# A change to a kernel

A Trainium2 kernel in raw Bass. Each change is traced through the code before it is run; then its result is given, and at the end why.

## The inputs

The reference program's inputs, by name, type and shape:

~~~text
x: float32 [32, 256, 256]
ctx_1024: float32 [32, 77, 256]
g_xattn: float32 [2]
g_ffn: float32 [2]
L0_xattn_Wq: float32 [256, 256]
L0_xattn_bq: float32 [256]
L0_xattn_Wkv: float32 [512, 256]
L0_xattn_bkv: float32 [512]
L0_xattn_Wo: float32 [256, 256]
L0_xattn_bo: float32 [256]
L0_ffn_w_freq_real: float32 [256, 256]
L0_ffn_w_freq_imag: float32 [256, 256]
L0_ffn_bias: float32 [256]
L1_xattn_wq: float32 [256, 256]
L1_xattn_wk: float32 [256, 256]
L1_xattn_wv: float32 [256, 256]
L1_xattn_wo: float32 [256, 256]
L1_xattn_rel_bias: float32 [32, 16]
L1_ffn_gate_w: float32 [8, 256]
L1_ffn_w_up: float32 [8, 512, 256]
L1_ffn_w_down: float32 [8, 256, 512]
L1_ffn_expert_bias: float32 [8]
~~~

## The kernel

This version passes the check below. Parts that the changes do not touch are left out, as marked.

~~~python
import math
from contextlib import ExitStack, contextmanager
import numpy as np
import concourse.bass as bass
from concourse import mybir
F32, F32R, BF16 = mybir.dt.float32, mybir.dt.float32r, mybir.dt.bfloat16
U32, I32 = mybir.dt.uint32, mybir.dt.int32
ALU, ACT, AX = mybir.AluOpType, mybir.ActivationFunctionType, mybir.AxisListType
P = 128
B, T, D = 32, 256, 256
S = 77
H, DH = 16, 16
G, HG = 2, 8
NC, NK = T // P, D // P
S0, S1 = 64, S - 64
NJ = HG // 2
MAIN, REST = HG * S0, HG * S1
KEYS = MAIN + REST
VW = DH + 1
GV = HG * VW
E, HID = 8, 512
# ... lines 22 to 31 stand in the diff
TURNS = ("t0", "a0", "t1", "t2", "a1", "t3")
def buckets(distance):
    nb, most = 16, 128
    rp = np.abs(distance)
    exact = nb // 2
    ratio = np.log(np.maximum(rp, 1).astype(np.float32) / np.float32(exact))
    large = exact + (ratio / np.float32(math.log(most / exact)) * np.float32(nb - exact)).astype(np.int32)
    return (distance > 0) * nb + np.where(rp < exact, rp, np.minimum(large, nb - 1))
def constants():
    p = np.arange(P)
    ident = np.eye(P)
    head_of_dim = p[:, None] // DH == np.arange(HG)
    head_of_rest = p[:, None] // S1 == np.arange(HG)
# ... lines 45 to 48 left out
    before = p[:, None] < p[None, :]
    k = np.arange(LINE)
    hot = np.zeros((32, LINE))
    hot[buckets(S - 1 - k), k] = 1
    a = 2 * np.pi * (np.outer(np.arange(D), np.arange(D)) % D) / D
    f = np.float32
    return {
        "c_ident": ident.astype(f), "c_head_of_dim": head_of_dim.astype(f), "c_head_of_rest": head_of_rest.astype(f),
        "c_expand": expand.astype(f), "c_before": before.astype(f), "c_hot": hot.astype(f),
        "c_cos": np.cos(a).astype(f), "c_sin": np.sin(a).astype(f),
    }
WQ0, WK0, WO0, WQ1, WK1, WO1, WF, WV0, WV1 = range(9)
# ... lines 61 to 67 stand in the diff
    part2 = ExitStack()
    def sbuf(ctx, name, shape, dt=F32):
        return ctx.enter_context(nc.sbuf_tensor(name, shape, dt))
    with keep:
        sems = {}
        def sem(name):
            if name not in sems:
                sems[name] = keep.enter_context(nc.semaphore(name))
            return sems[name]
        bank = [keep.enter_context(nc.psum_tensor(f"bank{i}", [P, 512], F32)) for i in range(5, 8)]
        sc = keep.enter_context(nc.psum_tensor("scores", [P, 5, 512], F32))
        bankA, bankB, bankC = bank
        ident = sbuf(keep, "ident", [P, P])
        run = sbuf(keep, "run", [P, E])
        token_id = sbuf(keep, "token_id", [P, NC])
        gates = sbuf(keep, "gates", [P, 4])
        first_row = sbuf(keep, "first_row", [P, E])
        tile_table = sbuf(keep, "tile_table", [1, 2 * NT], I32)
        sb1 = lambda name, shape, dt=F32: sbuf(part1, name, shape, dt)
# ... lines 87 to 142 left out
        score = sb1("score", [P, NC, E])
        biased = sb1("biased", [P, NC, E])
        top = sb1("top", [P, NC, E])
        top_i = sb1("top_i", [P, NC, E], U32)
        top_f = sb1("top_f", [P, NC, 2])
        hot = sb1("hot", [P, 2, NC, E])
        hot_s = sb1("hot_s", [P, 2, NC, E])
        weight = [sb1(f"weight{u}", [P, 2, NC]) for u in range(2)]
        hot_sum = sb1("hot_sum", [P, NC, E], BF16)
        place_e = sb1("place_e", [P, NC, E])
        hot_p = sb1("hot_p", [P, 2, NC, E])
        place_f = sb1("place_f", [P, 2, NC])
# ... lines 155 to 162 stand in the diff
        tiles_f = sb1("tiles_f", [P, E])
        until = sb1("until", [P, E])
        shift = sb1("shift", [P, E])
        step_of = sb1("step_of", [P, E])
        tile_no, rows_f, expert_f, past = (xn[0][:].rearrange("p c d -> p (c d)")[0:1, NT:2 * NT], xn[0][:].rearrange("p c d -> p (c d)")[0:1, 0:NT], xn[1][:].rearrange("p c d -> p (c d)")[0:1, 0:NT],
                                  xn[1][:].rearrange("p c d -> p (c d)")[0:1, NT:2 * NT])
        zero_rows = sb1("zero_rows", [P, ROW])
        wf_gate = sb1("wf_gate", [P, 1])
        mark_act = sb1("mark_act", [P, 1])
        mark_dve = sb1("mark_dve", [P, 1])
        fft_in = pr[0][:].rearrange("p g j t -> p (g j t)").rearrange("p (n k d) -> p n k d", n=4, k=NK)
        w_raw = {w: pr[1][:].rearrange("p g j t -> p (g j t)").rearrange("p (n k d) -> p n k d", n=4, k=NK)[:, n]
                 for n, w in enumerate((WQ0, WK0, WO0, WV0))}
        w_raw |= {w: t[:] for w, t in ((WQ1, x[0]), (WK1, x[1]), (WO1, xn[0]), (WV1, xn[1]))}
        WEIGHTS = ((WQ0, "wq0_t"), (WK0, "wk0_t"), (WO0, "wo0_t"), (WV0, "wv0_t"),
                   (WQ1, "L1_xattn_wq"), (WK1, "L1_xattn_wk"), (WO1, "L1_xattn_wo"), (WV1, "L1_xattn_wv"))
        rflat = [r[:].rearrange("p j c d -> p (j c d)") for r in routed]
        fft_neg, fft_ut = (rflat[0][:, n * 512:(n + 1) * 512].rearrange("p (k d) -> p k d", k=NK) for n in range(2))
        fft_vt, wf_full = (rflat[1][:, n * 512:(n + 1) * 512].rearrange("p (k d) -> p k d", k=NK) for n in range(2))
        before_f = x_end[:, 0, 0:P]
        bias_f = pr[0][:].rearrange("p g j t -> p (g j) t")
        bias_rest_f = pr_rest[0][:]
# ... lines 185 to 190 left out
        bank_ht = (sc[:, 4], bankC[:])
        SMALL = 16 * 16
        TABLES = 16 * (2 + HG + 4 * NC)
        LINKS = 52
        TOKEN_BANKS = ((0, 0), (0, 1), (G, 0), (1, 0), (1, 1))
        def view(t, offset, dims, part0=0, parts=P):
            row = t[:].ap[0][0]
            return bass.AP(t, part0 * row + offset, [[row, parts], *dims])
        sb2 = lambda name, shape, dt=F32: sbuf(part2, name, shape, dt)
        part1.close()
        up_hi = sb2("up_hi", [P, E, NK * HID], F32R)
        up_lo = sb2("up_lo", [P, E, NK * HID], F32R)
# ... lines 203 to 209 stand in the diff
        relu = [sb2(f"relu{i}", [P, HID]) for i in range(2)]
        h = [sb2(f"h{i}", [P, HID]) for i in range(2)]
        ht_hi = [sb2(f"ht_hi{i}", [P, NH, P], F32R) for i in range(2)]
        ht_lo = [sb2(f"ht_lo{i}", [P, NH, P], F32R) for i in range(2)]
        y = [sb2(f"y{i}", [P, D]) for i in range(DEEP)]
        def passes(hi_a, lo_a, hi_b, lo_b):
            return ((hi_a, hi_b), (lo_a, hi_b), (hi_a, lo_b))
        def cols(t, l, u, g, tile):
            return t[:, l, u, g, tile * P:tile * P + (P if tile < NJ else REST)]
        def carrier(engine):
            engine.sem_inc(sem("carried"), 1)
        def num(t, per, more):
# ... lines 222 to 282 left out
        def part1_order(do, fori):
# ... lines 284 to 287 left out
            def first_half(t, before, after):
                half(do, (0, t, 0), True, steps(before, {5: [("values", 1, t)], 7: [("values_rest", 1, t)]}, spread_steps(0, 1, t), start_steps(1, t), after))
# ... lines 290 to 320 left out
            with fori(0, PAIRS - 1) as it:
# ... lines 322 to 340 left out
                do[stage](1, t)
        def in_order(fori, up, x_turn, down, h_turn):
            def step(k, j, end=None):
                if end is None or j + 1 < end:
                    up(k, j + 1)
                if end is None or j + 2 < end:
                    x_turn(k, j + 2)
                h_turn(k, j)
                if j > 0:
                    down(k, j - 1)
            x_turn(0, 0)
            up(0, 0)
# ... lines 353 to 362 stand in the diff
        block = keep.enter_context(nc.Block())
        @block.sync
        def _(sp):
            small = [
                (ident[:], a["c_ident"]), (head_of_dim[:], a["c_head_of_dim"]), (head_of_rest[:], a["c_head_of_rest"]),
                (before_f[:], a["c_before"]), (table[:], a["L1_xattn_rel_bias"]),
                (bq[:], a["L0_xattn_bq"].rearrange("(g p) -> p g", p=P)),
                (bk[:, 0, :], a["L0_xattn_bkv"][0:D].rearrange("(g p) -> p g", p=P)),
                (bv_row[:], a["L0_xattn_bkv"][D:2 * D].partition_broadcast(P)),
                (bo_row[:], a["L0_xattn_bo"].partition_broadcast(P)),
                (ffn_row[:], a["L0_ffn_bias"].partition_broadcast(P)),
                (eb_row[:], a["L1_ffn_expert_bias"].partition_broadcast(P)),
# ... lines 375 to 391 left out
            sp.wait_ge(sem("fft_done"), 1)
            sp.wait_ge(sem("w_split"), 2)
            line = bias_line.tensor
            for e in range(2):
                sp.dma_start(bias_f[e * S0:(e + 1) * S0],
                             bass.AP(line, e * LINE, [[1, S0], [2 * LINE, G * NJ], [1, T]])).then_inc(sem("tab_in"), 16)
            for hh in range(HG):
                sp.dma_start(bias_rest_f[hh * S1:(hh + 1) * S1],
                             bass.AP(line, hh * LINE + S0, [[1, S1], [HG * LINE, G], [1, T]])).then_inc(sem("tab_in"), 16)
            for c in range(NC):
                for g in range(G):
                    start = g * HG * LINE + c * P
                    sp.dma_start(bias_t_f[:, c, g], bass.AP(line, start, [[1, P], [LINE, HG], [1, S0]])).then_inc(sem("tab_in"), 16)
                    sp.dma_start(bias_t_rest_f[:, c, g], bass.AP(line, start + S0, [[1, P], [LINE, HG], [1, S1]])).then_inc(sem("tab_in"), 16)
            sp.wait_ge(sem("zero_ready"), 2)
            sp.dma_start(acc[TOK:TOK + P, :], zero_rows[:, 0:D]).then_inc(sem("acc_zero"), 16)
            sp.wait_ge(sem("setup_vec"), 1)
            sp.wait_ge(sem("setup_act"), 1)
            def loads(t):
                for u in range(2):
                    wait(sp, f"c_hi_ready{u}", num(t, 1, 0))
                    wait(sp, f"c_lo_ready{u}", num(t, 1, 0))
                    sp.dma_start(ctx[u][:], a["ctx_t"][bass.ds(num(t, 2, u), 1), :, :]
                                 .rearrange("b (k p) s -> p (b k) s", p=P)).then_inc(sem(f"ctx_in{u}"), 16)
            def load_x(u, t):
                wait(sp, f"x_added{u}", num(t, 3, 0))
                sp.dma_start(x[u][:], a["x_rows"][bass.ds(num(t, 2 * T, u * T), T), :]
                             .rearrange("(c p) d -> p c d", p=P)).then_inc(sem(f"x_in{u}"), 16)
            def store_x(u, t):
                sp.wait_ge(sem(f"x_added{u}"), num(t, 3, 3))
                sp.dma_start(acc[bass.ds(num(t, 2 * T, u * T), T), :].rearrange("(c p) d -> p c d", p=P), x_end[:])\
                  .then_inc(sem(f"x_out{u}"), 16)
            part1_order({"loads": loads, "load_x": load_x, "store_x": store_x}, sp.Fori)
            sp.wait_ge(sem("ranks_done1"), PAIRS)
            sp.wait_ge(sem("id_next"), 2 * PAIRS)
            sp.wait_ge(sem("place_ready1"), PAIRS)
            for u in range(2):
                sp.wait_ge(sem(f"routed_ready{u}"), PAIRS)
# ... lines 430 to 436 stand in the diff
                    sp.wait_ge(sem("part_lo"), n - 3)
# ... lines 438 to 455 stand in the diff
            pool.memset(rows_each[:], float(T)).then_inc(sem("consts"), 1)
            pool.memset(bk[:, 1, :], 0.0).then_inc(sem("consts"), 1)
            pool.memset(ones_b[:], 1.0).then_inc(sem("consts"), 1)
            pool.iota(iota_e[:], pattern=[[1, E]], base=0, channel_multiplier=0,
                      allow_small_or_imprecise_dtypes=True).then_inc(sem("consts"), 1)
            pool.iota(first_row[:], pattern=[[CAP, E]], base=0, channel_multiplier=0,
                      allow_small_or_imprecise_dtypes=True).then_inc(sem("consts"), 1)
            pool.iota(run[:], pattern=[[CAP, E]], base=0, channel_multiplier=0,
                      allow_small_or_imprecise_dtypes=True).then_inc(sem("consts"), 1)
            pool.iota(token_id[:], pattern=[[P, NC]], base=0, channel_multiplier=1,
                      allow_small_or_imprecise_dtypes=True).then_inc(sem("consts"), 1)
            pool.iota(tile_table[:, 0:NT], pattern=[[1, NT]], base=0, channel_multiplier=0).then_inc(sem("consts"), 1)
            pool.iota(own_row[:], pattern=[[0, 1]], base=0, channel_multiplier=1,
                      allow_small_or_imprecise_dtypes=True).then_inc(sem("consts"), 1)
            pool.memset(zero_rows[:, 0:D], 0.0).then_inc(sem("zero_ready"), 1)
            pool.iota(zero_rows[:, D:ROW], pattern=[[0, 1]], base=TOK, channel_multiplier=1,
                      allow_small_or_imprecise_dtypes=True).then_inc(sem("zero_ready"), 1)
            pool.wait_ge(sem("bias_t_ready"), 2)
            pool.wait_ge(sem("small_copied"), 5)
            pool.wait_ge(sem("line_done"), 1)
            pool.memset(vb[:], 0.0).then_inc(sem("vb_zero"), 1)
            pool.wait_ge(sem("vb_zero"), 1)
            for e in range(2):
                for l in range(2):
                    for u in range(2):
                        pool.memset(view(vb, (l * 2 + u) * G * NJ * GV + e * VW + DH,
                                         [[NJ * GV, G], [GV + 2 * VW, NJ], [1, 1]], e * S0, S0), 1.0).then_inc(sem("v_ones"), 1)
                pool.wait_ge(sem("v_ones"), 4 * (e + 1))
            pool.wait_ge(sem("small_in"), SMALL)
            for l in range(2):
                for u in range(2):
# ... lines 487 to 500 left out
            def norm(s, u, t):
                if s < 2:
                    pool.wait_ge(sem(f"xn_ready{u}"), num(t, 4, s + 1))
                    pool.tensor_tensor(x[u][:], x[u][:], (bo_row, ffn_row)[s][:, None, :].to_broadcast([P, NC, D]), ALU.add)\
                        .then_inc(sem(f"x_biased{u}"), 1)
            def spread(l, u, t, n):
# ... lines 507 to 513 left out
                pool.tensor_tensor(to[:, l, u, g, 0:MAIN].rearrange("p (h s) -> p h s", h=HG),
                                   k[:, l, g, u, None, 0:S0].to_broadcast([P, HG, S0]), mask.to_broadcast([P, HG, S0]), ALU.mult)
                pool.tensor_tensor(to[:, l, u, g, MAIN:KEYS].rearrange("p (h s) -> p h s", h=HG),
                                   k[:, l, g, u, None, S0:S].to_broadcast([P, HG, S1]), mask.to_broadcast([P, HG, S1]), ALU.mult)\
                    .then_inc(sem(f"kb_ready{l}{u}"), 1)
            def weights(u, t):
# ... lines 520 to 522 left out
                for j in range(2):
                    last = pool.tensor_tensor(hot_s[:, j], hot[:, j], score[:], ALU.mult)
                last.then_inc(sem(f"halved{u}"), 1)
                step = 1
                for width in (4, 2):
                    pool.wait_ge(sem(f"halved{u}"), num(t, 3, step))
                    pool.tensor_tensor(hot_s[:, :, :, 0:width], hot_s[:, :, :, 0:width], hot_s[:, :, :, width:2 * width], ALU.add)\
# ... lines 530 to 532 left out
                pool.tensor_tensor(weight[u][:], hot_s[:, :, :, 0], hot_s[:, :, :, 1], ALU.add).then_inc(sem(f"weight_ready{u}"), 1)
# ... lines 534 to 537 left out
                pool.tensor_tensor(token_id[:], token_id[:], rows_each[:], ALU.add).then_inc(sem("id_next"), 1)
            def send(u, t):
                pool.wait_ge(sem(f"place_ready{u}"), num(t, 1, 1))
                pool.wait_ge(sem(f"routed_ready{u}"), num(t, 1, 1))
                pool.wait_ge(sem(f"id_ready{u}"), num(t, 1, 1))
                carrier(pool)
                for j in range(2):
                    for c in range(NC):
                        pool.indirect_dma_start(
                            out=sorted_rows, out_offset=bass.IndirectOffsetOnAxis(ap=place[u][:, j, c:c + 1], axis=0),
                            in_=routed[u][:, j, c, :], in_offset=None).then_inc(sem(f"scattered{u}"), 16)
            pool.wait_ge(sem("consts"), 10)
            pool.wait_ge(sem("setup_vec"), 1)
            part1_order({
                "split_ctx": split_ctx, "stats0": lambda u, t: pow_var(0, u, t), "output": lambda l, u, t: pow_var(2 * l + 1, u, t),
                "ffn": lambda u, t: pow_var(2, u, t), "norm": norm, "spread": spread, "weights": weights, "send": send,
# ... lines 554 to 574 stand in the diff
            act.activation(gates[:], gates[:], ACT.Tanh).then_inc(sem("gates_ready"), 1)
            act.activation(expand[:], expand_raw, ACT.Copy).then_inc(sem("small_copied"), 1)
            act.activation(ident_r[:], ident[:], ACT.Copy).then_inc(sem("small_copied"), 1)
            act.activation(ident_b[:], ident[:], ACT.Copy).then_inc(sem("small_copied"), 1)
            act.activation(before_b[:], before_f[:], ACT.Copy).then_inc(sem("small_copied"), 1)
            act.activation(wg_hi[:], wg_raw[:], ACT.Copy).then_inc(sem("small_copied"), 1)
            act.wait_ge(sem("w_in"), 16 * len(WEIGHTS))
            act.wait_ge(sem("gates_ready"), 1)
            for w, _name in WEIGHTS:
                scale = gates[:, WO.index(w):WO.index(w) + 1] if w in WO else 1.0
                act.activation(w_hi[:, w], w_raw[w], ACT.Copy, scale=scale).then_inc(sem("w_hi_ready"), 1)
            act.wait_ge(sem("wf_sum"), 1)
# ... lines 587 to 618 left out
            def turn_max(u, t, l, g):
                act.wait_ge(sem(f"mt_done{u}"), num(t, 2 * G, l * G + g + 1))
                act.activation(neg_mx[u][:, g], sc[0:HG, G * g, 0:T], ACT.Copy, scale=-1.0).then_inc(sem(f"neg_mx_ready{u}"), 1)
            def exp(u, t, l, g):
# ... lines 623 to 626 left out
                if g < G:
                    act.activation(pr[u][:, g].rearrange("p j t -> p (j t)"), sc[:, 2 * g:2 * g + 2, :].rearrange("p b n -> p (b n)"),
                                   ACT.Exp, scale=scale).then_inc(sem(f"exp_done{u}"), 1)
                else:
                    act.activation(pr_rest[u][:].rearrange("p g t -> p (g t)"), sc[0:REST, 4, :], ACT.Exp, scale=scale)\
# ... lines 632 to 642 left out
                last.then_inc(sem(f"routed_ready{u}"), 1)
            part1_order({"split_ctx": split_ctx, "keys": keys, "turn": turn, "queries": queries, "turn_max": turn_max,
                         "exp": exp, "choose": choose, "weigh": weigh}, act.Fori)
            for n in range(2 * E):
                act.wait_ge(sem(f"raw_in{n % 4}"), 16 * (n // 4 + 1))
                act.activation((up_hi, down_hi)[n % 2][:, n // 2], raw[n % 4][:], ACT.Copy).then_inc(sem("part_hi"), 1)
            def xt_part(k, j):
                act.wait_ge(sem("xe_used"), k * DEEP + (j + 1))
                act.activation(xt_hi[j % 2][:].rearrange("p k t -> p (k t)"), sc[:, j % 2, 0:D], ACT.Copy).then_inc(sem("xt_hi_ready"), 1)
            def up_part(k, j):
                act.wait_ge(sem("up_done"), k * DEEP + (j + 1))
                act.activation(relu[j % 2][:], sc[:, 2 + j % 2, :], ACT.Relu).then_inc(sem("relu_ready"), 1)
# ... lines 655 to 661 stand in the diff
                act.activation(ht_hi[j % 2][:].rearrange("p k t -> p (k t)"), bank_ht[j % 2], ACT.Copy).then_inc(sem("ht_hi_ready"), 1)
            in_order(act.Fori, up_part, xt_part, down_part, ht_part)
        @block.vector
        def _(dve):
            links = [0]
            def link(ins, t=(0, 0)):
                links[0] += 1
                ins.then_inc(sem("dve_link"), 1)
                dve.wait_ge(sem("dve_link"), links[0] if isinstance(t[0], int) else t[0] * LINKS + links[0])
            dve.wait_ge(sem("fft_in"), 64)
            dve.tensor_scalar(fft_neg, fft_in[:, 3], -1.0, None, ALU.mult).then_inc(sem("fft_uv_out"), 1)
            dve.wait_ge(sem("fft_uv"), 1)
            dve.tensor_copy(fft_ut, sc[:, 0, :].rearrange("p (k n) -> p k n", k=NK)).then_inc(sem("fft_uv_out"), 1)
            dve.tensor_copy(fft_vt, sc[:, 1, :].rearrange("p (k n) -> p k n", k=NK)).then_inc(sem("fft_uv_out"), 1)
            dve.wait_ge(sem("line_done"), 1)
            dve.tensor_copy(line_sb, sc[0:H, 2, 0:LINE]).then_inc(sem("line_ready"), 1)
            dve.wait_ge(sem("gates_ready"), 1)
            link(dve.tensor_scalar(wf_gate[:], gates[:, 2:3], 1.0 / D, None, ALU.mult))
            link(dve.tensor_scalar(bo_row[:], bo_row[:], gates[:, 0:1], None, ALU.mult))
            link(dve.tensor_scalar(ffn_row[:], ffn_row[:], gates[:, 2:3], None, ALU.mult))
            dve.wait_ge(sem("w_in"), 16 * len(WEIGHTS))
            for n, (w, _name) in enumerate(WEIGHTS):
                dve.wait_ge(sem("w_hi_ready"), n + 1)
                scale = gates[:, WO.index(w):WO.index(w) + 1] if w in WO else 1.0
                last = dve.scalar_tensor_tensor(out=w_lo[:, w], in0=w_raw[w], scalar=scale, in1=w_hi[:, w],
                                                op0=ALU.mult, op1=ALU.subtract)
# ... lines 688 to 691 left out
            dve.tensor_scalar(wf_full, sc[:, 4, :].rearrange("p (k n) -> p k n", k=NK), wf_gate[:, 0:1], None, ALU.mult)\
# ... lines 693 to 704 left out
            def keys(l, t):
                dve.wait_ge(sem(f"k_hi_ready{l}"), num(t, 1, 1))
                for g in range(G):
                    last = dve.scalar_tensor_tensor(
                        out=k_lo[:, l, g].rearrange("p u s -> p (u s)"), in0=(bankA, bankC)[l][:, g * 2 * SP:(g + 1) * 2 * SP],
                        scalar=bk[:, l, g:g + 1], in1=k_hi[:, l, g].rearrange("p u s -> p (u s)"), op0=ALU.add, op1=ALU.subtract)
                last.then_inc(sem(f"k_lo_ready{l}"), 1)
            def stats_of(s, u, t):
# ... lines 713 to 722 left out
                dve.tensor_scalar(var[u][:], mv[u][:, :, 1], EPS, None, ALU.add).then_inc(sem(f"var_ready{u}"), 1)
            def norm(s, u, t):
# ... lines 725 to 728 left out
                for c in range(NC):
                    last = dve.tensor_scalar(to[:, c], rows[:, c], mv[u][:, c, 0:1], rstd[u][:, c:c + 1], ALU.subtract, ALU.mult)
# ... lines 731 to 735 left out
            def add_x(s, u, t):
# ... lines 737 to 741 left out
                dve.tensor_tensor((x_end if s == 2 else x[u])[:].rearrange("p c d -> p (c d)"), x[u][:].rearrange("p c d -> p (c d)"),
                                  bankB[:], ALU.add).then_inc(sem(f"x_added{u}"), 1)
                dve.wait_ge(sem(f"x_added{u}"), num(t, 3, s + 1))
                stats_of(s + 1, u, t)
            def values(u, t):
                dve.wait_ge(sem(f"v_done{u}"), num(t, 2, 1))
                for l in range(2):
                    for e in range(2):
# ... lines 750 to 752 left out
                        if l == 0:
                            last = dve.tensor_tensor(dst, src, view(bv_row, e * DH, pat, e * S0, S0), ALU.add)
# ... lines 755 to 757 left out
            def values_rest(u, t):
                dve.wait_ge(sem(f"v_done{u}"), num(t, 2, 2))
                wait(dve, f"v_ready{1 - u}", num(t, 2, 2 * u))
                link(dve.tensor_tensor(v_tmp[:], bankA[0:REST, 0:D], bv_row[0:REST, :], ALU.add), t)
                for g in range(G):
                    mask = head_of_rest[0:REST, :, None].to_broadcast([REST, HG, DH])
                    dve.tensor_tensor(vr[:, 0, u, g, :, 0:DH], v_tmp[:, g * P:(g + 1) * P].rearrange("p (h d) -> p h d", h=HG), mask, ALU.mult)
                    last = dve.tensor_tensor(vr[:, 1, u, g, :, 0:DH], bankA[0:REST, D + g * P:D + (g + 1) * P].rearrange("p (h d) -> p h d", h=HG), mask, ALU.mult)
                last.then_inc(sem(f"v_ready{u}"), 1)
            def queries_low(u, t, l, g):
                dve.wait_ge(sem(f"q_hi_ready{u}"), num(t, 2 * G, l * G + G))
                dve.scalar_tensor_tensor(
                    out=q_lo[u][:, g], in0=bankA[:, g * T:(g + 1) * T], scalar=bq[:, g:g + 1] if l == 0 else bk[:, 1, g:g + 1],
                    in1=q_hi[u][:, g], op0=ALU.add, op1=ALU.subtract).then_inc(sem(f"q_lo_ready{u}"), 1)
            def by_token(u, t, l, n):
                dve.wait_ge(sem(f"m_done{u}"), num(t, 10, l * 5 + n + 1))
                g, c = TOKEN_BANKS[n]
                if g < G:
                    dve.tensor_reduce(mx[u][:, c, g * HG:(g + 1) * HG], sc[:, NC * g + c, :].rearrange("p (h s) -> p h s", h=HG),
                                      AX.X, ALU.max).then_inc(sem(f"m_read{u}"), 1)
                else:
                    dve.tensor_reduce(mx_rest[:].rearrange("p c h -> p (c h)"), sc[:, 4, 0:NC * G * REST].rearrange("p (h s) -> p h s", s=S1),
# ... lines 780 to 784 left out
            def sums(u, t, l, c, g):
                if g == 0:
                    return
                o = sc[:, c, 0:H * VW].rearrange("p (h v) -> p h v", v=VW)
                dve.wait_ge(sem(f"pvc_done{u}"), num(t, 2 * NC, l * NC + c + 1))
                link(dve.reciprocal(rden[:, c], o[:, :, DH]), t)
                dve.tensor_tensor(xn[u][:, c].rearrange("p (h d) -> p h d", d=DH), o[:, :, 0:DH],
                                  rden[:, c, :, None].to_broadcast([P, H, DH]), ALU.mult).then_inc(sem(f"attn_ready{u}"), 1)
            def choose(u, t):
                dve.wait_ge(sem(f"es_ready{u}"), num(t, 1, 1))
                link(dve.tensor_scalar(e1[:], es[u][:], 1.0, None, ALU.add), t)
                wait(dve, f"weight_ready{1 - u}", num(t, 1, u))
                link(dve.reciprocal(score[:], e1[:]), t)
                link(dve.tensor_tensor(biased[:], score[:], eb_row[:, None, :].to_broadcast([P, NC, E]), ALU.add), t)
# ... lines 799 to 806 left out
            def columns(u, t):
# ... lines 808 to 813 left out
                dve.tensor_tensor(hot_sum[:], hot[:, 0], hot[:, 1], ALU.add).then_inc(sem(f"hot_ready{u}"), 1)
            def places(u, t):
                dve.wait_ge(sem(f"ranks_done{u}"), num(t, 1, 1))
                ranks = bankB
                link(dve.tensor_tensor(place_e[:], ranks[:, 0:NC * E].rearrange("p (c e) -> p c e", c=NC),
                                       run[:, None, :].to_broadcast([P, NC, E]), ALU.add), t)
                link(dve.tensor_tensor(place_e[:, 1], ranks[:, NC * E:NC * E + E], place_e[:, 1], ALU.add), t)
                for c in range(NC):
                    link(dve.tensor_tensor(run[:], ranks[:, (NC + c) * E:(NC + c + 1) * E], run[:], ALU.add), t)
                for j in range(2):
                    last = dve.tensor_tensor(hot_p[:, j], hot[:, j], place_e[:], ALU.mult)
                link(last, t)
                link(dve.tensor_reduce(place_f[:], hot_p[:], AX.X, ALU.add), t)
                wait(dve, f"scattered{u}", num(t, 64, 0))
                dve.tensor_copy(place[u][:], place_f[:]).then_inc(sem(f"place_ready{u}"), 1)
            @contextmanager
            def loop(start, end):
                before = links[0]
                with dve.Fori(start, end) as it:
                    yield it
                    assert links[0] - before == LINKS, links[0] - before
                links[0] = before + (end - start) * LINKS
            part1_order({
                "keys": keys, "stats0": lambda u, t: stats_of(0, u, t), "norm": norm, "turn_low": turn_low,
                "output": lambda l, u, t: add_x(2 * l, u, t), "ffn": lambda u, t: add_x(1, u, t), "values": values,
                "values_rest": values_rest, "queries_low": queries_low, "by_token": by_token, "join_max": join_max, "sums": sums,
                "choose": choose, "columns": columns, "places": places,
# ... lines 841 to 861 stand in the diff
                after(dve.scalar_tensor_tensor(out=rows_f[:], in0=past[:], scalar=step_of[0:1, e - 1:e], in1=rows_f[:],
                                               op0=ALU.mult, op1=ALU.add))
                if e > 1:
                    after(dve.tensor_tensor(expert_f[:], expert_f[:], past[:], ALU.add))
            after(dve.tensor_scalar(past[:], tile_no[:], until[0:1, E - 1:E], None, ALU.is_lt))
            after(dve.tensor_scalar(rows_f[:], rows_f[:], float(-IDLE), None, ALU.add))
            after(dve.tensor_tensor(rows_f[:], rows_f[:], past[:], ALU.mult))
            after(dve.tensor_scalar(rows_f[:], rows_f[:], float(IDLE), None, ALU.add))
            after(dve.tensor_copy(tile_table[:, 0:NT], rows_f[:]))
            dve.tensor_copy(tile_table[:, NT:2 * NT], expert_f[:]).then_inc(sem("table_ready"), 1)
            for n in range(2 * E):
                dve.wait_ge(sem("part_hi"), n + 1)
                dve.tensor_tensor((up_lo, down_lo)[n % 2][:, n // 2], raw[n % 4][:], (up_hi, down_hi)[n % 2][:, n // 2], ALU.subtract)\
                    .then_inc(sem("part_lo"), 1)
# ... lines 876 to 883 stand in the diff
            def up_part(k, j):
                dve.wait_ge(sem("relu_ready"), k * DEEP + (j + 1))
                dve.scalar_tensor_tensor(out=h[j % 2][:], in0=sc[:, 2 + j % 2, :], scalar=0.0, in1=relu[j % 2][:], op0=ALU.max, op1=ALU.mult)\
                   .then_inc(sem("h_ready"), 1)
            def ht_part(k, j):
                dve.wait_ge(sem("ht_hi_ready"), k * DEEP + (j + 1))
                dve.tensor_tensor(ht_lo[j % 2][:].rearrange("p k t -> p (k t)"), bank_ht[j % 2],
                                  ht_hi[j % 2][:].rearrange("p k t -> p (k t)"), ALU.subtract).then_inc(sem("ht_lo_ready"), 1)
            in_order(dve.Fori, up_part, xt_part, lambda k, j: None, ht_part)
        @block.tensor
        def _(pe):
            def product(dst, pairs):
# ... lines 896 to 901 left out
            for m in range(NK):
                part = slice(m * P, (m + 1) * P)
                product(sc[:, 0, m * D:(m + 1) * D], [(w[:, k, part], f[:, k]) for w, f in ((re, cos), (im, sin)) for k in range(NK)])
                last = product(sc[:, 1, m * D:(m + 1) * D], [(w[:, k, part], f[:, k]) for w, f in ((re, sin), (fft_neg, cos)) for k in range(NK)])
            last.then_inc(sem("fft_uv"), 1)
            pe.wait_ge(sem("small_in"), SMALL)
            product(sc[0:H, 2, 0:LINE], [(table[:], hot_raw)]).then_inc(sem("line_done"), 1)
            pe.wait_ge(sem("fft_uv_out"), 3)
            for m in range(NK):
                part = slice(m * P, (m + 1) * P)
                last = product(sc[:, 4, m * D:(m + 1) * D], [(w[:, k, part], f[:, k]) for w, f in ((fft_ut, cos), (fft_vt, sin)) for k in range(NK)])
# ... lines 913 to 939 left out
            def turn(name, u, t, more):
# ... lines 941 to 949 left out
                for k in range(NK):
                    for c in range(NC):
                        last = pe.transpose(bankC[:, k * T + c * P:k * T + (c + 1) * P], rows[:, c, k * P:(k + 1) * P], ident[:])
# ... lines 953 to 980 left out
            def by_token(u, t, l, n):
# ... lines 982 to 987 left out
                for g, c in (TOKEN_BANKS[n],) if n != 2 else [(g, c) for c in range(NC) for g in range(G)]:
                    b = c * G + g
                    dst, cut = (sc[:, NC * g + c], slice(0, MAIN)) if n != 2 else (sc[:, 4, b * REST:(b + 1) * REST], slice(MAIN, KEYS))
# ... lines 991 to 995 left out
            def turn_max(u, t, l, g):
                pe.wait_ge(sem(f"mx_ready{u}"), num(t, 2 * G, l * G + g + 1))
                for c in range(NC):
                    last = pe.transpose(sc[0:HG, G * g, c * P:(c + 1) * P], mx[u][:, c, g * HG:(g + 1) * HG], ident[:])
                last.then_inc(sem(f"mt_done{u}"), 1)
            def by_key(u, t, l, g, tiles):
# ... lines 1002 to 1004 left out
                for gg, j in [(g, j) for j in tiles] if g < G else [(n, NJ) for n in range(G)]:
                    rows = P if j < NJ else REST
                    dst = sc[:, 2 * gg + j // 2, (j % 2) * T:(j % 2 + 1) * T] if j < NJ else sc[0:REST, 4, gg * T:(gg + 1) * T]
# ... lines 1008 to 1014 left out
            def sums(u, t, l, c, g):
# ... lines 1016 to 1022 left out
                last = product(sc[:, c, g * GV:(g + 1) * GV], pairs)
# ... lines 1024 to 1033 left out
                pe.wait_ge(sem(f"hot_ready{u}"), num(t, 1, 1))
                flat = hot_sum[:].rearrange("p c e -> p (c e)")
                pe.matmul(bankB[:, 0:NC * E], before_b[:], flat, start=True, stop=True)
                pe.matmul(bankB[:, NC * E:2 * NC * E], ones_b[:], flat, start=True, stop=True).then_inc(sem(f"ranks_done{u}"), 1)
            pe.wait_ge(sem("setup_vec"), 1)
            pe.wait_ge(sem("setup_act"), 1)
            pe.wait_ge(sem("w_split"), 3)
            part1_order({
                "keys": keys, "keys_taken": keys_taken, "values": values, "values_rest": values_rest, "turn": turn, "output": output, "ffn": ffn,
                "queries": queries, "by_token": by_token, "turn_max": turn_max, "by_key": by_key, "sums": sums, "gate": gate,
                "places": places,
            }, pe.Fori)
# ... lines 1046 to 1058 stand in the diff
                e = experts.pop(("up", id(k), j)) if ("up", id(k), j) in experts else expert_of(k, j)
                pe.wait_ge(sem("xt_hi_ready"), k * DEEP + (j + 1))
                pe.wait_ge(sem("xt_lo_ready"), k * DEEP + (j + 1))
                product(sc[:, 2 + j % 2], [(m[:, n], w.rearrange("p e n -> p (e n)")[:, bass.ds(e * (NK * HID) + n * HID, HID)]) for n in range(NK)
                                           for m, w in passes(xt_hi[j % 2], xt_lo[j % 2], up_hi[:], up_lo[:])]).then_inc(sem("up_done"), 1)
            def h_turn(k, j):
                if j + 2 < 2 * DEEP:
                    experts["up", id(k), j + 2] = expert_of(k, j + 2)
                pe.wait_ge(sem("h_ready"), k * DEEP + (j + 1))
                for n in range(NH):
                    last = pe.transpose(bank_ht[j % 2][:, n * P:(n + 1) * P], h[j % 2][:, n * P:(n + 1) * P], ident[:])
                last.then_inc(sem("ht_done"), 1)
            def down(k, j):
# ... lines 1072 to 1076 left out
                product((bankA, bankB)[j % 2][:, 0:D], [(m[:, n], w.rearrange("p e n -> p (e n)")[:, bass.ds(e * (NH * D) + n * D, D)]) for n in range(NH)
                                                        for m, w in passes(ht_hi[j % 2], ht_lo[j % 2], down_hi[:], down_lo[:])]).then_inc(sem("down_done"), 1)
            in_order(pe.Fori, up, x_turn, down, h_turn)
        part2.close()
_CONSTANTS = constants()
def kernel(**inputs):
    import concourse.bacc as bacc
    from concourse.bass_utils import run_bass_kernel_spmd
    nc = bacc.Bacc("TRN2", target_bir_lowering=False, num_devices=1)
    arrays = {k: np.asarray(v) for k, v in inputs.items()}
    kv = arrays.pop("L0_xattn_Wkv")
    arrays["wq0_t"] = arrays.pop("L0_xattn_Wq").T
    arrays["wk0_t"] = kv[:D].T
    arrays["wv0_t"] = kv[D:].T
    arrays["wo0_t"] = arrays.pop("L0_xattn_Wo").T
    arrays["w_gate_t"] = arrays.pop("L1_ffn_gate_w").T
    arrays["w_up_t"] = arrays.pop("L1_ffn_w_up").transpose(0, 2, 1)
    arrays["w_down_t"] = arrays.pop("L1_ffn_w_down").transpose(0, 2, 1)
    arrays["ctx_t"] = arrays.pop("ctx_1024")[:, ::-1].transpose(0, 2, 1)
    arrays["x_rows"] = arrays.pop("x").reshape(TOK, D)
    arrays |= _CONSTANTS
    arrays = {k: np.ascontiguousarray(v) for k, v in arrays.items()}
    aps = {k: nc.dram_tensor(k, v.shape, mybir.dt.from_np(v.dtype), kind="ExternalInput").ap() for k, v in arrays.items()}
    out = nc.dram_tensor("out", [TOK + P, D], F32, kind="ExternalOutput").ap()
    build(nc, aps, out)
    result = run_bass_kernel_spmd(nc, [arrays], core_ids=[0]).results[0]["out"]
    return result[:TOK].reshape(B, T, D)
~~~

## The check

Each version is built for the chip and then run in the instruction-level simulator with its race detector on. The run must end, and the outputs must be finite and agree with the reference within bounds. A version can fail by a data race, a semaphore race, a deadlock, NaN or inf, wrong values, a read of memory that it has not written, or a refusal by the build. The simulator fills memory that was never written with NaN and refuses most reads of bytes that still belong to an earlier tile.

## Change 1, to the kernel above

~~~diff
--- before.py
+++ after.py
@@ -22,10 +22,14 @@
 NH = HID // P
 TOK = B * T
 PAIRS = B // 2
-CAP = TOK + P
+NB = 2
+ROWS = NB * P
+CAP = TOK + ROWS
 IDLE = E * CAP
-NT = 2 * TOK // P + E
+NT = 2 * TOK // ROWS + E
+BLOCKS = NB * NT
 DEEP = 8
+RING = DEEP // NB
 ROW = D + 1
 EPS = 1e-5
 LINE = T + S - 1
@@ -61,7 +65,7 @@
 WQ, WK, WO = (WQ0, WQ1), (WK0, WK1), (WO0, WO1)
 def build(nc, a, out):
     acc = out
-    sorted_rows = nc.dram_tensor("sorted_rows", [IDLE + P, ROW], F32, kind="Internal").ap()
+    sorted_rows = nc.dram_tensor("sorted_rows", [IDLE + ROWS, ROW], F32, kind="Internal").ap()
     bias_line = nc.dram_tensor("bias_line", [H, LINE], F32, kind="Internal").ap()
     keep = ExitStack()
     part1 = ExitStack()
@@ -155,8 +159,8 @@
         place = [sb1(f"place{u}", [P, 2, NC], U32) for u in range(2)]
         routed = [sb1(f"routed{u}", [P, 2, NC, ROW]) for u in range(2)]
         own_row = sb1("own_row", [P, 1])
-        ends_f = sb1("ends_f", [P, E + 1])
-        ends = sb1("ends", [P, E + 1], U32)
+        ends_f = sb1("ends_f", [P, NB, E + 1])
+        ends = sb1("ends", [P, NB * (E + 1)], U32)
         count = sb1("count", [P, E])
         count_i = sb1("count_i", [P, E], I32)
         tiles_i = sb1("tiles_i", [P, E], I32)
@@ -203,7 +207,7 @@
         down_hi = sb2("down_hi", [P, E, NH * D], F32R)
         down_lo = sb2("down_lo", [P, E, NH * D], F32R)
         raw = [sb2(f"raw{i}", [P, 1024]) for i in range(4)]
-        xe = [sb2(f"xe{i}", [P, ROW]) for i in range(DEEP)]
+        xe = [sb2(f"xe{i}", [P, NB, ROW]) for i in range(RING)]
         ids = [sb2(f"ids{i}", [P, 1], U32) for i in range(DEEP)]
         xt_hi = [sb2(f"xt_hi{i}", [P, NK, P], F32R) for i in range(2)]
         xt_lo = [sb2(f"xt_lo{i}", [P, NK, P], F32R) for i in range(2)]
@@ -353,10 +357,10 @@
             x_turn(0, 1)
             for j in range(DEEP):
                 step(0, j)
-            with fori(0, NT // DEEP - 2) as k:
+            with fori(0, BLOCKS // DEEP - 2) as k:
                 for j in range(DEEP, 2 * DEEP):
                     step(k, j)
-            k = NT // DEEP - 2
+            k = BLOCKS // DEEP - 2
             for j in range(DEEP, 2 * DEEP):
                 step(k, j, 2 * DEEP)
             down(k, 2 * DEEP - 1)
@@ -430,7 +434,7 @@
                 sp.wait_ge(sem(f"x_out{u}"), PAIRS * 16)
                 sp.wait_ge(sem(f"scattered{u}"), PAIRS * 64)
             sp.wait_ge(sem("table_ready"), 1)
-            sp.wait_ge(sem("ended"), 16 * (E + 1))
+            sp.wait_ge(sem("ended"), 16 * NB * (E + 1))
             for n in range(2 * E):
                 if n >= 4:
                     sp.wait_ge(sem("part_hi"), n - 3)
@@ -438,18 +442,19 @@
                 name, k = (("w_up_t", NK), ("w_down_t", NH))[n % 2]
                 sp.dma_start(raw[n % 4][:].rearrange("p (k n) -> p k n", k=k),
                              a[name][n // 2].rearrange("(k p) n -> p k n", p=P)).then_inc(sem(f"raw_in{n % 4}"), 16)
-            def load(k, j):
-                if j >= DEEP:
-                    sp.wait_ge(sem("xe_used"), k * DEEP + (j - DEEP + 1))
-                    sp.wait_ge(sem("ids_ready"), k * DEEP + (j - DEEP + 1))
+            def load(k, i):
+                if i >= RING:
+                    sp.wait_ge(sem("xe_used"), k * DEEP + NB * (i - RING + 1))
+                    sp.wait_ge(sem("ids_ready"), k * DEEP + NB * (i - RING + 1))
                 carrier(sp)
-                row = sp.value_load(tile_table[0:1, bass.ds(k * DEEP + j, 1)], min_val=0, max_val=IDLE)
-                sp.dma_start(xe[j % DEEP][:], sorted_rows[bass.ds(row, P), :]).then_inc(sem(f"xe_in{j % DEEP}"), 16)
-            for j in range(DEEP):
-                load(0, j)
-            with sp.Fori(0, NT // DEEP - 1) as k:
-                for j in range(DEEP):
-                    load(k, DEEP + j)
+                row = sp.value_load(tile_table[0:1, bass.ds(k * RING + i, 1)], min_val=0, max_val=IDLE)
+                sp.dma_start(xe[i % RING][:], sorted_rows[bass.ds(row, ROWS), :].rearrange("(b p) d -> p b d", p=P))\
+                  .then_inc(sem(f"xe_in{i % RING}"), 16)
+            for i in range(RING):
+                load(0, i)
+            with sp.Fori(0, NT // RING - 1) as k:
+                for i in range(RING):
+                    load(k, RING + i)
         @block.gpsimd
         def _(pool):
             pool.memset(half_power[:], -0.5).then_inc(sem("consts"), 1)
@@ -554,21 +559,22 @@
             }, pool.Fori)
             pool.wait_ge(sem("ends_ready"), 1)
             pool.wait_ge(sem("zero_ready"), 2)
-            for e in range(E + 1):
+            for e in range(NB * (E + 1)):
                 pool.indirect_dma_start(out=sorted_rows, out_offset=bass.IndirectOffsetOnAxis(ap=ends[:, e:e + 1], axis=0),
                                         in_=zero_rows[:], in_offset=None).then_inc(sem("ended"), 16)
             pool.wait_ge(sem("acc_zero"), 16)
             for u in range(2):
                 pool.wait_ge(sem(f"x_out{u}"), 16 * PAIRS)
-            with pool.Fori(0, NT // DEEP) as k:
+            with pool.Fori(0, BLOCKS // DEEP) as k:
                 for j in range(DEEP):
                     pool.wait_ge(sem("y_ready"), k * DEEP + (j + 1))
                     pool.wait_ge(sem("ids_ready"), k * DEEP + (j + 1))
-                    pool.wait_ge(sem("added"), k * (DEEP * 16) + j * 16)
+                    if j % NB == 0:
+                        pool.wait_ge(sem("added"), k * (DEEP * 16) + j * 16)
                     carrier(pool)
                     pool.indirect_dma_start(out=acc, out_offset=bass.IndirectOffsetOnAxis(ap=ids[j][:], axis=0),
                                             in_=y[j][:], in_offset=None, compute_op=ALU.add).then_inc(sem("added"), 16)
-            pool.wait_ge(sem("added"), NT * 16)
+            pool.wait_ge(sem("added"), BLOCKS * 16)
         @block.scalar
         def _(act):
             act.wait_ge(sem("small_in"), SMALL)
@@ -655,7 +661,7 @@
             def down_part(k, j):
                 act.wait_ge(sem("down_done"), k * DEEP + (j + 1))
                 if j >= DEEP:
-                    act.wait_ge(sem("added"), k * (DEEP * 16) + (j + 1 - DEEP) * 16)
+                    act.wait_ge(sem("added"), k * (DEEP * 16) + ((j - DEEP) // NB + 1) * NB * 16)
                 act.activation(y[j % DEEP][:], (bankA, bankB)[j % 2][:, 0:D], ACT.Copy, scale=gates[:, 3:4]).then_inc(sem("y_ready"), 1)
             def ht_part(k, j):
                 act.wait_ge(sem("ht_done"), k * DEEP + (j + 1))
@@ -841,21 +847,22 @@
             }, loop)
             after = link
             after(dve.tensor_copy(tile_no[:], tile_table[:, 0:NT]))
-            after(dve.tensor_scalar(ends_f[:, 0:E], run[:], own_row[:, 0:1], None, ALU.add))
-            after(dve.tensor_scalar(ends_f[:, E:E + 1], own_row[:], float(IDLE), None, ALU.add))
-            dve.tensor_copy(ends[:], ends_f[:]).then_inc(sem("ends_ready"), 1)
+            for b in range(NB):
+                after(dve.tensor_scalar(ends_f[:, b, 0:E], run[:], own_row[:, 0:1], float(b * P), ALU.add, ALU.add))
+                after(dve.tensor_scalar(ends_f[:, b, E:E + 1], own_row[:], float(IDLE + b * P), None, ALU.add))
+            dve.tensor_copy(ends[:], ends_f[:].rearrange("p b e -> p (b e)")).then_inc(sem("ends_ready"), 1)
             after(dve.tensor_tensor(count[:], run[:], first_row[:], ALU.subtract))
-            after(dve.tensor_scalar(count_i[:], count[:], float(P - 1), None, ALU.add))
-            after(dve.tensor_scalar(tiles_i[:], count_i[:], P.bit_length() - 1, None, ALU.arith_shift_right))
+            after(dve.tensor_scalar(count_i[:], count[:], float(ROWS - 1), None, ALU.add))
+            after(dve.tensor_scalar(tiles_i[:], count_i[:], ROWS.bit_length() - 1, None, ALU.arith_shift_right))
             after(dve.tensor_copy(tiles_f[:], tiles_i[:]))
             after(dve.tensor_copy(until[:, 0:1], tiles_f[:, 0:1]))
             for e in range(1, E):
                 after(dve.tensor_tensor(until[:, e:e + 1], until[:, e - 1:e], tiles_f[:, e:e + 1], ALU.add))
-            after(dve.scalar_tensor_tensor(out=shift[:, 1:E], in0=until[:, 0:E - 1], scalar=float(-P), in1=first_row[:, 1:E],
+            after(dve.scalar_tensor_tensor(out=shift[:, 1:E], in0=until[:, 0:E - 1], scalar=float(-ROWS), in1=first_row[:, 1:E],
                                            op0=ALU.mult, op1=ALU.add))
             after(dve.tensor_copy(step_of[:, 0:1], shift[:, 1:2]))
             after(dve.tensor_tensor(step_of[:, 1:E - 1], shift[:, 2:E], shift[:, 1:E - 1], ALU.subtract))
-            after(dve.tensor_scalar(rows_f[:], tile_no[:], float(P), None, ALU.mult))
+            after(dve.tensor_scalar(rows_f[:], tile_no[:], float(ROWS), None, ALU.mult))
             after(dve.tensor_scalar(expert_f[:], tile_no[:], until[0:1, 0:1], None, ALU.is_ge))
             for e in range(1, E):
                 after(dve.tensor_scalar(past[:], tile_no[:], until[0:1, e - 1:e], None, ALU.is_ge))
@@ -876,8 +883,8 @@
             def xt_part(k, j):
                 dve.wait_ge(sem("xe_used"), k * DEEP + (j + 1))
                 if j >= DEEP:
-                    dve.wait_ge(sem("added"), k * (DEEP * 16) + (j + 1 - DEEP) * 16)
-                dve.tensor_copy(ids[j % DEEP][:], xe[j % DEEP][:, D:ROW]).then_inc(sem("ids_ready"), 1)
+                    dve.wait_ge(sem("added"), k * (DEEP * 16) + ((j - DEEP) // NB + 1) * NB * 16)
+                dve.tensor_copy(ids[j % DEEP][:], xe[j // NB % RING][:, j % NB, D:ROW]).then_inc(sem("ids_ready"), 1)
                 dve.wait_ge(sem("xt_hi_ready"), k * DEEP + (j + 1))
                 dve.tensor_tensor(xt_lo[j % 2][:].rearrange("p k t -> p (k t)"), sc[:, j % 2, 0:D],
                                   xt_hi[j % 2][:].rearrange("p k t -> p (k t)"), ALU.subtract).then_inc(sem("xt_lo_ready"), 1)
@@ -1046,13 +1053,13 @@
             pe.wait_ge(sem("part_hi"), 2 * E)
             pe.wait_ge(sem("part_lo"), 2 * E)
             def expert_of(k, j):
-                return pe.value_load(tile_table[0:1, bass.ds(k * DEEP + (j + NT), 1)], min_val=0, max_val=E - 1)
+                return pe.value_load(tile_table[0:1, bass.ds(k * RING + (j // NB + NT), 1)], min_val=0, max_val=E - 1)
             def x_turn(k, j):
                 if j > 2:
                     experts["down", id(k), j - 3] = expert_of(k, j - 3)
-                pe.wait_ge(sem(f"xe_in{j % DEEP}"), k * 16 + (j // DEEP + 1) * 16)
+                pe.wait_ge(sem(f"xe_in{j // NB % RING}"), k * 16 + (j // DEEP + 1) * 16)
                 for n in range(NK):
-                    last = pe.transpose(sc[:, j % 2, n * P:(n + 1) * P], xe[j % DEEP][:, n * P:(n + 1) * P], ident[:])
+                    last = pe.transpose(sc[:, j % 2, n * P:(n + 1) * P], xe[j // NB % RING][:, j % NB, n * P:(n + 1) * P], ident[:])
                 last.then_inc(sem("xe_used"), 1)
             experts = {}
             def up(k, j):
~~~

### Trace

1. Hunks in order.
- Constants: NB=2, ROWS=256, CAP=8448, IDLE=67584, NT=64+8=72, BLOCKS=144, RING=4.
- `sorted_rows` gets IDLE+256 rows.
- `ends_f` becomes [P,2,9] and `ends` [P,18].
- `xe` becomes four buffers [P,2,257]; `ids` and `y` stay eight deep.
- `in_order` trips use BLOCKS.
- SP waits for `ended` at 16*18 and loads 256 rows per DMA into `xe_in0..3`.
- Pool sends 18 end scatters, waits on `added` only at even j, and waits for BLOCKS*16 at the end.
- ACT and DVE wait on `added` in pairs.
- DVE builds the ends and the table with 256 in place of 128.
- PE indexes the table and `xe` by j//NB.

2. Trip counts. `in_order` runs 8 blocks, then `fori(0, 16)` of 8 = 128, then 8: 144 = BLOCKS. Pool: 18*8 = 144. SP: 4 + 17*4 = 72 = NT. All agree.

3. Do the table reads stay in bounds? `k * RING + i` peaks at 16*4+7 = 71. `expert_of` peaks at 64+7+72 = 143 in a table of 144. A loop trip that asks for j=16 has k at most 15: 60+8+72 = 140. The `xn` views take columns 0:72 and 72:144 of 512. In bounds throughout.

4. Are the table contents right? `count_i = count + 255`, shifted right by 8, is ceil(count/256). The sum over 8 experts of at most 16384 rows cannot exceed 72. For expert e the row is `tile_no*256 + first_row[e] - 256*until[e-1]`, which the `-ROWS` factor and `float(ROWS)` produce. Past the last used tile it becomes IDLE, and rows IDLE..IDLE+255 exist. The integers stay below 2^24, so fp32 is exact.

5. Is every row of a partial tile written? A tile reaches at most 255 rows beyond `run[e]`. The ends are `run + own_row + b*128`, b=0,1, so they cover run..run+255. An expert holds at most 8192 rows and CAP is 8448, so they never enter the next expert. The idle region gets both halves as well. The flattening "p b e -> p (b e)" gives 18 columns matching `range(NB * (E + 1))`. Each `ends_f` write is followed by `link`, which waits before `tensor_copy`. A [P,1] scalar with an fp32 immediate is an ordinary scalar pair. No NaN row reaches the loads.

6. Is `xe` overwritten early? First reuse: i=4 waits `xe_used >= 2` and `ids_ready >= 2`, so blocks 0 and 1 have left slot 0. Middle, k=5, i=6: both waits ask 40+6 = 46, covering blocks 44 and 45, which held slot 2. Last, k=16, i=7: 128+8 = 136, covering 134 and 135. PE block j waits on `xe_in{j//2%4}` at k*16+(j//8+1)*16: j=8 asks 32, the second load of slot 0; j=17 in the loop asks k*16+48, the third. One load at most is in flight per semaphore, because reuse follows PE's wait. DVE reads ids after `xe_used`, so its source is loaded. Ordered.

7. Source and destination of the load: [P,2,257] on both sides, with dim 0 alone stepping SBUF partitions. Four buffers of 2056 bytes equal eight of 1028. The part 1 growth is 72 bytes, while `tile_table` shrinks by 512. The part 2 writes that reuse part 1 space follow `table_ready` and `ended >= 288`, which are the last uses of the end data.

8. Could `added` be met by mixed increments? Pool issues adds 0 and 1 together, then at j=2 waits 32. ACT for block 8 waits ((0)//2+1)*32 = 32, and block 9 asks 32 too; block 10 asks 64. In the loop, j=17 on DVE asks k*128+160, all of blocks up to 9. No later pair starts before the full total of the earlier ones, so a threshold means whole pairs have landed. The `y` and `ids` reuse is protected by it. There is no semaphore race here.

9. Deadlock? DVE x-part 8 comes in step 6 and needs adds 0 and 1. Their downs occur in steps 1 and 2, and nothing in those adds waits for block 8. Clear.

10. What does dropping the odd wait leave unordered? For even j the add j and the add j+1 are both in flight with `compute_op=ALU.add` on `acc`. Do they name disjoint rows? Real tokens: both blocks belong to one tile, hence one expert, and a token chooses an expert once. Disjoint there.

11. Filler rows differ. Their id is column D of `zero_rows`, the iota `base=TOK, channel_multiplier=1`, so TOK+p for b=0 and again for b=1. An idle tile read at IDLE holds ids TOK..TOK+127 in block 0 and the same 128 ids in block 1. With counts of typical remainders idle tiles occur, since 72 tiles are reserved and all would be needed only if every expert just exceeded a multiple; in fact sum ceil(c/256) is at most 71, as the counts total exactly 64*256. So at least tile 71 is idle on any data, and blocks 142 and 143 both accumulate onto acc rows 8192..8319.

12. Does a line close this? For j=7 the guard `if j % NB == 0` skips the wait; the `y_ready` and `ids_ready` waits concern the operands, and `carrier(pool)` is only a semaphore increment. Sharing the Pool queue is no order: the Trainium skill's DMA page says two DMAs through one engine are unordered, and that an accumulate reads and later writes its destination with nothing holding the bytes between. The earlier form waited `added` at every j, which separated them. Nothing closes it.

13. Do the numbers suffer? Filler rows are zero, so relu and both products give 0 and each add contributes 0. The dump rows are cut by `result[:TOK]`. Values in the output stay right; only the unordered access itself is at issue. The unordered scatters of `send` and the end rows use distinct rows, so they are not the same case.

14. Weighing: loops, table, ring and semaphore totals hold. The fault found is the pair of accumulates on the shared dump rows, certain in tile 71. It is harmless to the values, so a detector that does not resolve the rows of an indirect DMA would let the kernel pass; the Trainium skill does not say how such rows are tracked. The forecast is a data race on `acc`, with considerable doubt for that reason.

Verdict before the run: it fails with a data race (chance of passing: 46 in 100).

### Result

The version failed with a data race.

~~~text
RaceCondition: Single-core race (core 0)
READ(out) without proper synchronization with prior op WRITE(out) that updates added to 112, but this READ only waited on added >= 96. Both are SDMA packets (numbered per (queue, engine) ring, over the whole run, in the order their producers registered them): prior is packet #152 on SWDGE queue 0 (qPoolDynamic) engine 8; current is packet #153 on SWDGE queue 0 (qPoolDynamic) engine 8: same ring (engine 8), but no packet from #152 up to (not including) #153 carries DMB, and a bit on the later packet itself orders nothing before it. Remedy: DMB on the earlier packet (or one between them) if the  [cut]
Prior Instruction I-885 :  PL DMACopy out=[dt.float32@out_set:[[256, 8320], [1, 256]]] in=[dt.float32@y6_set:[[256, 128], [1, 256]], dt.uint32@ids6_set:[[1, 128], [1, 1]], R[Pool_last_index_883]] queue=qPoolDynamic mode=Copy oob_is_err=True cce_op=AluOpType.add single_packet=False ant_dge_precooked=False  update:S[added]+=16
Current Instruction I-893 :  PL DMACopy out=[dt.float32@out_set:[[256, 8320], [1, 256]]] in=[dt.float32@y7_set:[[256, 128], [1, 256]], dt.uint32@ids7_set:[[1, 128], [1, 1]], R[Pool_last_index_891]] queue=qPoolDynamic mode=Copy oob_is_err=True cce_op=AluOpType.add single_packet=False ant_dge_precooked=False  update:S[added]+=16
~~~

## Trying a fix

Step 11 found it. The message's blocks 6 and 7 (`y6`, `y7`) are one tile: `added` reaches 112, the second add waited 96. Fillers 128 rows apart share a partition and an id, matching engine 8 twice. Its remedy text is cut. Distinct ids keep the paired adds.

~~~diff
--- before.py
+++ after.py
@@ -409,5 +409,6 @@
                     sp.dma_start(bias_t_rest_f[:, c, g], bass.AP(line, start + S0, [[1, P], [LINE, HG], [1, S1]])).then_inc(sem("tab_in"), 16)
             sp.wait_ge(sem("zero_ready"), 2)
-            sp.dma_start(acc[TOK:TOK + P, :], zero_rows[:, 0:D]).then_inc(sem("acc_zero"), 16)
+            for b in range(NB):
+                sp.dma_start(acc[TOK + b * P:TOK + (b + 1) * P, :], zero_rows[:, 0:D]).then_inc(sem("acc_zero"), 16)
             sp.wait_ge(sem("setup_vec"), 1)
             sp.wait_ge(sem("setup_act"), 1)
@@ -560,8 +561,14 @@
             pool.wait_ge(sem("ends_ready"), 1)
             pool.wait_ge(sem("zero_ready"), 2)
-            for e in range(NB * (E + 1)):
-                pool.indirect_dma_start(out=sorted_rows, out_offset=bass.IndirectOffsetOnAxis(ap=ends[:, e:e + 1], axis=0),
-                                        in_=zero_rows[:], in_offset=None).then_inc(sem("ended"), 16)
-            pool.wait_ge(sem("acc_zero"), 16)
+            pool.wait_ge(sem("acc_zero"), 16 * NB)
+            for b in range(NB):
+                if b > 0:
+                    pool.wait_ge(sem("ended"), 16 * b * (E + 1))
+                    pool.iota(zero_rows[:, D:ROW], pattern=[[0, 1]], base=TOK + b * P, channel_multiplier=1,
+                              allow_small_or_imprecise_dtypes=True).then_inc(sem("zero_ready"), 1)
+                    pool.wait_ge(sem("zero_ready"), 2 + b)
+                for e in range(b * (E + 1), (b + 1) * (E + 1)):
+                    pool.indirect_dma_start(out=sorted_rows, out_offset=bass.IndirectOffsetOnAxis(ap=ends[:, e:e + 1], axis=0),
+                                            in_=zero_rows[:], in_offset=None).then_inc(sem("ended"), 16)
             for u in range(2):
                 pool.wait_ge(sem(f"x_out{u}"), 16 * PAIRS)
@@ -1105,5 +1112,5 @@
     arrays = {k: np.ascontiguousarray(v) for k, v in arrays.items()}
     aps = {k: nc.dram_tensor(k, v.shape, mybir.dt.from_np(v.dtype), kind="ExternalInput").ap() for k, v in arrays.items()}
-    out = nc.dram_tensor("out", [TOK + P, D], F32, kind="ExternalOutput").ap()
+    out = nc.dram_tensor("out", [TOK + ROWS, D], F32, kind="ExternalOutput").ap()
     build(nc, aps, out)
     result = run_bass_kernel_spmd(nc, [arrays], core_ids=[0]).results[0]["out"]
~~~

Any tile's fillers, and both idle halves, now name distinct rows within 8192 to 8447, all zeroed first. The id rewrite follows nine finished scatters at `ended` 144, and later ones wait for `zero_ready` 3. SBUF does not grow; the totals 288 and 32 agree with the waits. Real rows in a tile stay distinct, since a token chooses an expert once. A left-out use of `acc_zero`, or a second hidden race, remains the main risk; a pass is likely. Chance of passing: 87 in 100.

The patched version passed the check.

The run confirms that the check accepts distinct ids with the paired adds kept; it was not run on a chip. The patch cures the fault. It gives up overlap between the two halves of the end scatters, since the in-place id rewrite waits for the first nine, and it moves the `acc_zero` wait ahead of them; no run tested that move alone. The forecast's "a token chooses an expert once" rests on left-out lines of `choose`.

## Why change 1 failed

The deciding rule, from the message and the Trainium skill's DMA page: without a barrier, a later packet on one ring may read before an earlier packet's write has landed, and an accumulate's late write can lose another. Before the change, Pool waited for `added` before every add. By the code, filler rows add zero to rows that `result[:TOK]` drops, so no output on a chip would be harmed.

The trace in hindsight. The forecast was right. Steps 11 and 12 decided it: duplicated dump ids and no wait at odd j.

Step 11 follows only idle tiles, and step 14 puts the fault at "certain in tile 71". That collision exists, since at most 71 of 72 tiles are used. The reported one comes at tile 3. The 16384 routed rows use at least 64 tiles, so tile 3 is not idle; it is likely a case the trace did not follow, a partial tile with fewer than 128 real rows.

Step 10's "a token chooses an expert once" rests on left-out lines of `choose`.

The result bears on step 14's doubt. The checker reported the pair 6/7 and not 0/1, 2/3 or 4/5, and it accepted the patched version, which still leaves each pair of adds unordered. So it likely resolves the indirect rows.

To carry over. When a wait between accumulating indirect DMAs is thinned to one per group, list the destination ids of the whole group, padding included, in partial as well as idle tiles. Unless something else orders the DMAs, the ids must be distinct across them, not only within one.
